# A change to a kernel

A Trainium2 kernel in raw Bass. Each change is traced through the code before it is run; then its result is given, and at the end why.

## The inputs

From the reference program:

~~~python
kernel_name = 'mk_metaformer_d1_conv_nchw512_r2_cfd832'
~~~

The reference program's inputs, by name, type and shape:

~~~text
x: float32 [128, 256, 9, 9]
L0_conv_alpha: float32 [1]
L0_conv_sa_key_w: float32 [256, 1, 3, 3]
L0_conv_sa_key_bn: float32 [4, 256]
L0_conv_sa_att_w1: float32 [256, 16, 1, 1]
L0_conv_sa_att_bn: float32 [4, 256]
L0_conv_sa_att_w2: float32 [32, 8, 1, 1]
L0_conv_sa_att_b2: float32 [32]
L0_conv_se_key_w: float32 [81, 1, 9]
L0_conv_se_key_b: float32 [81]
L0_conv_se_att_w1: float32 [81, 162]
L0_conv_se_att_bn: float32 [4, 81]
L0_conv_se_att_w2: float32 [9, 81]
L0_conv_se_att_b2: float32 [9]
L0_conv_se_val_w: float32 [256, 1, 3, 3]
L0_conv_se_val_b: float32 [256]
L0_ffn_Wr: float32 [8, 256]
L0_ffn_br: float32 [8]
L0_ffn_W1: float32 [8, 256, 512]
L0_ffn_b1: float32 [8, 512]
L0_ffn_W2: float32 [8, 512, 256]
L0_ffn_b2: float32 [8, 256]
~~~

## The kernel

This version passes the check below. Parts that the changes do not touch are left out, as marked.

~~~python
import concourse.bass as bass
from concourse import mybir
from contextlib import ExitStack
# ... lines 4 to 9 stand in the diff
G = 4
GROUPS = BS // G
PAIRS = GROUPS // 2
TOK = G * HW
SUB = TOK // 3
KB = HID // 128
QUAD = 4
QUADS = C // QUAD
DEPTH = 4
CHUNK = 32
TAP_ROWS = 64 + 11
WSCALE = 64.0
SLOTS = 256
REGION = BS * HW + SLOTS
TILES = -(-(2 * BS * HW + EXPERTS * (SLOTS - 1)) // (2 * SLOTS)) * 2
BAND0, BAND1 = 132, 160
# ... lines 26 to 33 stand in the diff
    fp32, fp16, bf16 = mybir.dt.float32, mybir.dt.float16, mybir.dt.bfloat16
    ALU, ACT, AX = mybir.AluOpType, mybir.ActivationFunctionType, mybir.AxisListType
    ctx = ExitStack()
    with ctx:
        def sb(name, shape, dt=fp32):
            return ctx.enter_context(nc.sbuf_tensor(name, shape, dt))
        def sem(name):
            return ctx.enter_context(nc.semaphore(name))
        def dram(name, shape):
            return nc.dram_tensor(name, shape, fp32, kind="Internal").ap()
        xn_d, k1_d, v_d, ks_d = (dram(n, [BS, C * HW]) for n in ("xn_d", "k1_d", "v_d", "ks_d"))
        rows_d = dram("rows_d", [EXPERTS * REGION + SLOTS, C])
        y_d = dram("y_d", [TILES * SLOTS, C])
        u_d = dram("u_d", [HW, 128, 136])
        ident_s = sb("ident_s", [128, 128])
# ... lines 49 to 54 left out
        se_ab = sb("se_ab", [HW, 3])
# ... lines 56 to 58 left out
        sa_ab = sb("sa_ab", [128, HALVES, 3])
# ... lines 60 to 68 left out
        big = sb("big", [128, C * HW])
        pool_ = sb("pool_", [128, C * HW])
        cursor = [0]
        def take(parts, *dims):
            n = 1
            for d in dims:
                n *= d
            a = pool_[0:parts, cursor[0]:cursor[0] + n]
            cursor[0] += n
            assert cursor[0] <= C * HW
            names = "abcde"[:len(dims)]
            if len(dims) > 1:
                a = a.rearrange(f"p ({' '.join(names)}) -> p {' '.join(names)}",
                                **{m: d for m, d in zip(names, dims)})
            return a
        aux = sb("aux", [128, 4608])
        aux_at = [0]
        def take_aux(parts, *dims, dt=fp32):
            n = 1
            for d in dims:
                n *= d
            words = n if dt != fp16 else n // 2
            a = aux[0:parts, aux_at[0]:aux_at[0] + words]
            aux_at[0] += words
            assert aux_at[0] <= 4608
            a = a if dt == fp32 else a.bitcast(dt)
            names = "abcde"[:len(dims)]
            if len(dims) > 1:
                a = a.rearrange(f"p ({' '.join(names)}) -> p {' '.join(names)}",
# ... lines 98 to 108 stand in the diff
        taps_s = take(11, 2, C)
        tapr_s = take(11, 2, C)
        taph_s = take(TAP_ROWS, C).bitcast(bf16).rearrange("p (v c) -> p v c", v=2)
# ... lines 112 to 121 stand in the diff
        a_s = take(HW + 1, 2, G, C)
        lg_s = take(128, G * 4, D)
        st_s = take(128, 4, G * 4)
        ap_s = take(128, G * 4, 15)
        t1_s = take(128, G * 4, 32)
        ar_s = take(128, G * 4, 16)
        arx_s = take(128, G * 4, 128)
        a0_s = take(128, G, BAND0)
        a1_s = take(128, G, BAND1)
        a2_s = take(128, HALVES, TOK)
        e_s = take(128, 2, HALVES, G, HW)
        sm_s = take(128, 2, 4, HALVES * G)
        cursor[0] = 0
        w1_s = take(128, EXPERTS * 2 * HID).bitcast(fp16).rearrange("p (s n) -> p s n", s=2)
        w2_s = take(128, EXPERTS * KB * C).bitcast(fp16).rearrange("p (s n) -> p s n", s=2)
        b2_s = take(128, EXPERTS * C)
        rin_s = take(128, 2, 2, C)
# ... lines 139 to 148 left out
        aux_at[0] = 0
        xf_s = take_aux(SUB, 2, 3, C)
        xs_s = take_aux(128, HALVES, TOK)
        bs_s = take_aux(SUB, 3, 10)
        pr_s = take_aux(SUB, 3, 4, EXPERTS)
        cmp_s = take_aux(SUB, 2, 3, EXPERTS * EXPERTS)
        hot_s = take_aux(SUB, 3, 3, EXPERTS)
        tot_s = take_aux(SUB, EXPERTS)
        at_s = take_aux(SUB, 3, EXPERTS)
        pick_s = take_aux(SUB, 4, 3, EXPERTS)
        aux_at[0] = 0
        tab_s = take_aux(1, 4, TILES)
        tcmp_s = take_aux(1, 2, TILES, EXPERTS)
        zero_s = take_aux(128, 2, C)
        step_s = take_aux(SUB, 2, GROUPS * 6)
        aux_at[0] = 0
        xh_s = take_aux(128, 2, 2, HALVES * SLOTS, dt=fp16)
        hf_s = take_aux(128, KB * SLOTS)
        hh_s = take_aux(128, 2, 2, KB, SLOTS, dt=fp16)
# ... lines 168 to 174 stand in the diff
                   whi_c wlo_c b2_in ones_v rm_p rw_c xs_c t1_p rl_p lgr_c var2_c ln_c rstd_c nmr_c probs_c ex2_c
                   tot_c tri_p xft_c idx_c sent0 sent1 scat0 scat1 base_c pad_out tab_r rin0 rin1 tt_p xhi_c xlo_c h_p gel_c
                   hhi_c hlo_c w2_p yo_c yst0 yst1 idx2_c gat0 gat1 mx0_c mix_c back_p fin_c out_s""".split()
        S = {n: sem(n) for n in names}
        def by_pixel(buf):
# ... lines 180 to 191 stand in the diff
                             (se_bn_s[:, :], se_bn), (sa_w1_s[:, :, :, :], sa_w1), (sa_w2_s[:, :, :], sa_w2),
                             (sa_bn_s[:, :, :], sa_bn), (sa_b2_s[:, :], sa_b2), (router_s[:, :, :], router),
                             (router_bias_s[:, :], router_bias), (lower_s[:, :], lower), (b1_s[:, :], ffn_b1),
                             (before_s[:, :], before),
                             (region_s[:, :], region_start), (turn_s[:, :], turn), (kb_s[:, :], key_bias)):
# ... lines 197 to 217 stand in the diff
                    cols = bass.ds(q * (QUAD * HW), QUAD * HW)
                    for dst, src, made in ((v_d, v_s, "v_c"), (ks_d, ks_s, "ks_c")):
# ... lines 220 to 227 stand in the diff
                    rows = bass.ds(g * G, G)
                    if not first:
                        sp.wait_ge(S["se1_p"], 2 * g - 2)
                    for k, src in enumerate((xn_d, k1_d)):
                        sp.dma_start(kq_s[:, par, k],
                                     src[rows, :].rearrange("b (i j) -> i b j", j=C)).then_inc(S[f"kq_in{par}"], 16)
                    if not first:
                        sp.wait_ge(S["t_c"], g - 1 + CREDIT)
                    for dst, src, come in ((kc_s, ks_d, "c_in"), (xc_s, xn_d, "c_in"), (kr_s, k1_d, "rk_in"),
                                           (xr_s, x, "rk_in")):
                        for h in range(HALVES):
                            sp.dma_start(dst[:, par, h],
                                         src[rows, h * 128 * HW:(h + 1) * 128 * HW]
                                         .rearrange("b (c p) -> c b p", p=HW)).then_inc(S[f"{come}{par}"], 16)
            load_pair(0, first=True)
            with sp.Fori(1, PAIRS) as i:
                load_pair(i)
            sp.wait_ge(S["x1_c"], GROUPS + CREDIT)
            sp.dma_start(b2_s, bass.AP(ffn_b2.tensor, 0, [[0, 128], [1, EXPERTS * C]])).then_inc(S["b2_in"], 16)
# ... lines 247 to 275 left out
            with sp.Fori(1, TILES // 2 - 1) as i:
                for par in range(2):
# ... lines 278 to 280 left out
                    sp.wait_ge(S["yo_c"], t - 1 + CREDIT)
                    store_rows(t - 2, par)
            for t in range(TILES - 4, TILES):
                sp.wait_ge(S["yo_c"], t + 1 + CREDIT)
                store_rows(t, t % 2)
            with sp.Fori(0, GROUPS) as g:
                sp.wait_ge(S["fin_c"], g + 1 + CREDIT)
                for h in range(HALVES):
                    sp.dma_start(out[bass.ds(g * G, G), h * 128 * HW:(h + 1) * 128 * HW]
                                 .rearrange("b (c p) -> c b p", p=HW),
                                 big[:, bass.ds(g * (HALVES * TOK) + h * TOK, TOK)]
                                 .rearrange("c (b p) -> c b p", p=HW)).then_inc(S["out_s"], 16)
            sp.wait_ge(S["out_s"], 16 * HALVES * GROUPS)
# ... lines 294 to 316 stand in the diff
                pe.wait_ge(S["pt_c"], q - 1 + CREDIT)
                for c in range(QUAD):
                    last = nc.tensor.matmul(ps[0:HW, 4 + par, c * BS:(c + 1) * BS], xq_s[:, par, c, :],
                                            ident_s[:, :], start=True, stop=True)
                last.then_inc(S["tq_p"], 1)
            per_chunk = CHUNK // QUAD
            with pe.Fori(0, C // CHUNK) as i:
                turn_quad(i * per_chunk, 0)
                pe.wait_ge(S["ks_c"], i * per_chunk + CREDIT)
                pe.wait_ge(S["tapc_c"], i + 1)
                for n in range(9):
# ... lines 328 to 331 left out
                    for m in range(9):
                        last = nc.tensor.matmul(flat[:, m * 2 * CHUNK:(m + 1) * 2 * CHUNK].rearrange("p (v c) -> p v c", v=2),
# ... lines 334 to 336 left out
                    last.then_inc(S["mb_p"], 1)
                for k in range(per_chunk):
# ... lines 339 to 344 left out
                    pe.wait_ge(S["pt_c"], q + 1 + CREDIT)
                    if k >= 2:
                        pe.wait_ge(S["ks_c"], q - 1 + CREDIT)
                    b0 = 6 if par == 0 else 2
                    for c in range(QUAD):
                        o = ps[:, b0 + c // 2, (c % 2) * 2 * HW:(c % 2 + 1) * 2 * HW]
                        last = nc.tensor.matmul(o, pt_s[:, par, c, :], m_s[:, k * QUAD + c, :, :]
                                                .rearrange("p v n -> p (v n)"), start=True, stop=True)
                    last.then_inc(S["cv_p"], 1)
            pe.wait_ge(S["phase_a"], 1)
            def keys(g, par, i, back):
# ... lines 356 to 360 left out
                for n in range(2):
                    for k in range(2):
                        last = nc.tensor.matmul(ps[0:HW, n, :], se_w1_s[:, k, :],
                                                kq_s[:, par, k, 2 * n:2 * n + 2, :].rearrange("p b j -> p (b j)"),
                                                start=k == 0, stop=k == 1)
                    last.then_inc(S["se1_p"], 1)
            def spatial_1(g, par, i):
                pe.wait_ge(S[f"c_in{par}"], 64 * (i + 1))
                pe.wait_ge(S["e_c"], g + CREDIT)
# ... lines 370 to 380 left out
            def tap_logits(g):
                pe.wait_ge(S["a_c"], 2 * g + 2)
                for j in range(G * 4):
                    last = nc.tensor.matmul(ps[:, 0, j * D:(j + 1) * D],
                                            a_s[:, j // 8, j % 8 // 2, (j % 2) * 128:(j % 2 + 1) * 128],
                                            se_w2_s[:, :], start=True, stop=True)
                last.then_inc(S["lg_p"], 1)
            def unmasked(g, par, i):
                pe.wait_ge(S["arx_c"], i)
                for n in range(2):
                    pe.wait_ge(S["msk_c"], 2 * g - 1 + n + CREDIT)
                    for b in range(2):
                        for h in range(HALVES):
                            last = nc.tensor.transpose(ps[:, 5 - n, b * C + h * 128:b * C + (h + 1) * 128],
                                                       arx_s[:, par * 8 + (2 * n + b) * 2 + h, :], ident_s[:, :])
                    last.then_inc(S["raw_p"], 1)
            def band(g, par, i):
                pe.wait_ge(S[f"v_in{par}"], 32 * i)
                pe.wait_ge(S["msk_c"], 2 * (g + 1) + CREDIT)
                pe.wait_ge(S["x1_c"], g + CREDIT)
                for b in range(G):
                    v0, v1 = vc_s[:, par, 0, b, :], vc_s[:, par, 1, b, :]
                    o = slice(b * HW, (b + 1) * HW)
                    nc.tensor.matmul(ps[:, 6, o], a0_s[:, b, 0:128], v0, start=True, stop=False,
                                     skip_group_check=True)
                    nc.tensor.matmul(ps[96:128, 6, o], a1_s[:, b, 0:32], v1, start=False, stop=True,
                                     skip_group_check=True)
                    nc.tensor.matmul(ps[:, 7, o], a1_s[:, b, 32:160], v1, start=True, stop=False,
                                     skip_group_check=True)
                    last = nc.tensor.matmul(ps[0:4, 7, o], a0_s[:, b, 128:132], v0, start=False, stop=True,
                                            skip_group_check=True)
                last.then_inc(S["band_p"], 1)
# ... lines 413 to 437 left out
            for h in range(HALVES):
                last = nc.tensor.matmul(ps[:, 2, 0:EXPERTS], ones_s[:, :], router_s[:, h, :], start=h == 0, stop=h == 1)
            last.then_inc(S["rm_p"], 1)
            pe.wait_ge(S["rw_c"], 1)
            with pe.Fori(0, GROUPS // 2) as i:
                for par in range(2):
# ... lines 444 to 446 left out
                    pe.wait_ge(S["xft_c"], g - 1 + CREDIT)
                    for s in range(3):
                        for h in range(HALVES):
                            last = nc.tensor.transpose(
                                ps[0:SUB, b0 + s // 2, (s % 2) * C + h * 128:(s % 2) * C + (h + 1) * 128],
                                xs_s[:, h, s * SUB:(s + 1) * SUB], ident_s[:, :])
                    last.then_inc(S["t1_p"], 1)
                    pe.wait_ge(S["lgr_c"], g + CREDIT)
                    for s in range(3):
                        for h in range(HALVES):
                            last = nc.tensor.matmul(ps[0:SUB, 2, s * EXPERTS:(s + 1) * EXPERTS],
                                                    xs_s[:, h, s * SUB:(s + 1) * SUB], router_s[:, h, :],
                                                    start=h == 0, stop=h == 1)
                    last.then_inc(S["rl_p"], 1)
# ... lines 461 to 464 left out
            def turn_rows(t, par, come, first=False):
                pe.wait_ge(S[f"rin{par}"], 16 * come)
                if not first:
                    pe.wait_ge(S["xlo_c"], t - 1)
                for h in range(HALVES):
                    for s in range(2):
                        last = nc.tensor.transpose(ps[:, par, h * SLOTS + s * 128:h * SLOTS + (s + 1) * 128],
                                                   rin_s[:, par, s, h * 128:(h + 1) * 128], ident_s[:, :])
                last.then_inc(S["tt_p"], 1)
            def up(t, par, first=False):
                e = pe.value_load(tabi_s[0:1, 1, bass.ds(t, 1)], min_val=0, max_val=EXPERTS - 1)
                pe.wait_ge(S["xlo_c"], t + 1)
                if not first:
                    pe.wait_ge(S["gel_c"], 4 * (t - 1) + CREDIT)
                pe.sem_inc(S["settle_p"], 1)
                for j in range(KB):
                    o = ps[:, 2 + 2 * par + j // 2, (j % 2) * SLOTS:(j % 2 + 1) * SLOTS]
                    n = 0
                    for k in range(HALVES):
                        for a, b in ((0, 0), (0, 1), (1, 0)):
                            last = nc.tensor.matmul(o, w1_s[:, a, bass.ds(e * (2 * HID) + (k * HID + j * 128), 128)],
# ... lines 486 to 488 left out
                    last.then_inc(S["h_p"], 1)
            def down(t, par):
                e = pe.value_load(tabi_s[0:1, 1, bass.ds(t, 1)], min_val=0, max_val=EXPERTS - 1)
                pe.wait_ge(S["hlo_c"], t + 1)
                pe.wait_ge(S["yo_c"], t - 1 + CREDIT)
                for s in range(2):
                    n = 0
                    for j in range(KB):
                        for a, b in ((0, 0), (0, 1), (1, 0)):
                            last = nc.tensor.matmul(ps[:, 6 + par, s * C:(s + 1) * C],
# ... lines 499 to 502 left out
                last.then_inc(S["w2_p"], 1)
# ... lines 504 to 517 left out
            with pe.Fori(0, GROUPS) as g:
                pe.wait_ge(S["mix_c"], g + 1)
                pe.wait_ge(S["fin_c"], g + CREDIT)
                for h in range(HALVES):
                    for s in range(3):
                        last = nc.tensor.transpose(ps[:, h, s * SUB:(s + 1) * SUB], mix_s[:, s, h * 128:(h + 1) * 128],
                                                   ident_s[0:SUB, 0:SUB])
                last.then_inc(S["back_p"], 1)
        @block.vector
        def _(dve):
            done = {"before": 0, "links": 0, "roots": 0}
            def link(ins):
                done["links"] += 1
                ins.then_inc(S["ch_d"], 1)
                dve.wait_ge(S["ch_d"], done["before"] + done["links"])
            def inverse_root(var, eps, scale, dst):
                nc.vector.tensor_scalar(dst, var, scale, eps, ALU.mult, ALU.add).then_inc(S["var_c"], 1)
# ... lines 535 to 541 stand in the diff
                link(nc.vector.tensor_tensor(ab[:, :, 0:1], ab[:, :, 0:1], gg, ALU.mult))
# ... lines 543 to 564 stand in the diff
            link(nc.vector.tensor_tensor(tapbn_s[:, 0, :], tapbn_s[:, 0, :], tapbn_s[:, 1, :], ALU.mult))
            link(nc.vector.tensor_scalar(tapbn_s[:, 0, :], tapbn_s[:, 0, :], taprow_s[:, 0:1], taprow_s[:, 1:2],
                                         ALU.mult, ALU.add))
            link(nc.vector.tensor_tensor(taps_s[:, 1, :], taps_s[:, 1, :], tapbn_s[:, 0, :], ALU.mult))
            for k in range(3):
                part = taph_s[32 * k:32 * k + 11]
                left = taps_s if k == 0 else tapr_s
                link(nc.vector.tensor_copy(part, left))
                if k < 2:
                    link(nc.vector.tensor_tensor(tapr_s, left, part, ALU.subtract))
            nc.vector.memset(pt_s[:, :, :, :], 1.0).then_inc(S["tab_c"], 1)
            with dve.Fori(0, C // CHUNK) as i:
                dve.wait_ge(S["mb_p"], i * 9 + CREDIT)
                nc.vector.tensor_copy(tapc_s[:, :, :], taph_s[:, :, bass.ds(i * CHUNK, CHUNK)]).then_inc(S["tapc_c"], 1)
                for n in range(1, 9, 2):
                    dve.wait_ge(S["mb_p"], i * 9 + n + 1 + CREDIT)
                    if n == 1:
                        dve.wait_ge(S["cv_p"], i * 8 + CREDIT)
                    flat = ps[0:HW + 1, 2:4, :].rearrange("p b n -> p (b n)")[:, 0:9 * 2 * CHUNK]
                    nc.vector.tensor_copy(m_s[:, :, :, n * 9:(n + 1) * 9].rearrange("p c v m -> p m v c"),
                                          flat.rearrange("p (m v c) -> p m v c", m=9, v=2)).then_inc(S["mb_e1"], 1)
                for k in range(CHUNK // QUAD):
                    q, par = i * (CHUNK // QUAD) + k, k % 2
                    dve.wait_ge(S["tq_p"], q + 1 + CREDIT)
# ... lines 589 to 596 stand in the diff
            dve.wait_ge(S["phase_a"], 1)
            def pixel_maximum(g, par):
                for h in range(HALVES):
                    dve.wait_ge(S["l2_p"], g * 2 + h + 1)
                    ins = nc.vector.reduce_max(sm_s[:, par, 0, h * G:(h + 1) * G],
                                               ps[:, 2 + h, 0:TOK].rearrange("p (b n) -> p b n", b=G), axis=AX.X)
                link(ins)
                bb = sa_b2_s[:, :].unsqueeze(2).to_broadcast([128, HALVES, G])
                m3 = sm_s[:, par].rearrange("p k (h b) -> p k h b", h=HALVES)
                link(nc.vector.tensor_tensor(m3[:, 1], m3[:, 0], bb, ALU.add))
                nc.vector.tensor_tensor(m3[:, 2], bb, m3[:, 1], ALU.subtract).then_inc(S["l2m_c"], 1)
            def mask_bands(g):
                for n in range(2):
                    dve.wait_ge(S["raw_p"], g * 2 + n + 1 + CREDIT)
                    raw = ps[:, 5 - n, :].rearrange("p (b c) -> p b c", b=2)
                    nc.vector.tensor_tensor(a0_s[:, 2 * n:2 * n + 2, :], raw[:, :, 0:BAND0],
                                            band_s[:, 0:BAND0].unsqueeze(1).to_broadcast([128, 2, BAND0]), ALU.mult)
                    nc.vector.tensor_tensor(a1_s[:, 2 * n:2 * n + 2, :], raw[:, :, BAND1_START:C],
                                            band_s[:, BAND0:].unsqueeze(1).to_broadcast([128, 2, BAND1]),
                                            ALU.mult).then_inc(S["msk_c"], 1)
            def x1_rows(g):
                return big[:, bass.ds(g * (HALVES * TOK), HALVES * TOK)]
            def without_band(g, par):
                dve.wait_ge(S["e_c"], g + 1 + CREDIT)
# ... lines 621 to 627 left out
                nc.vector.scalar_tensor_tensor(x1_rows(g), e_s[:, par].rearrange("p h b n -> p (h b n)"),
                                               alpha_s[:, 1:2], kr_s[:, par].rearrange("p h b n -> p (h b n)"),
                                               ALU.mult, ALU.add).then_inc(S["t_c"], 1)
            def add_band(g):
                dve.wait_ge(S["band_p"], g + 1 + CREDIT)
                dve.wait_ge(S["t_c"], g + 1 + CREDIT)
                rows = x1_rows(g).rearrange("p (h t) -> p h t", h=HALVES)
                nc.vector.tensor_tensor(rows, rows, ps[:, 6:8, 0:TOK], ALU.add).then_inc(S["x1_c"], 1)
            def tap_softmax(i):
                wide = [128, G * 4, D]
                dve.wait_ge(S["lg_p"], i + 1 + CREDIT)
                lg = ps[:, 0, 0:G * 4 * D].rearrange("p (j d) -> p j d", d=D)
                link(nc.vector.reduce_max(st_s[:, 0, :], lg, axis=AX.X))
                nc.vector.tensor_tensor(lg_s, lg, st_s[:, 0, :].unsqueeze(2).to_broadcast(wide),
                                        ALU.subtract).then_inc(S["lgs_c"], 1)
# ... lines 643 to 657 left out
                for r in range(1, 4):
                    ins = nc.vector.scalar_tensor_tensor(ar_s, t1_s[:, :, 16 - 4 * r:32 - 4 * r], rot_s[:, 4 + r:5 + r],
# ... lines 660 to 662 left out
                    else:
                        ins.then_inc(S["ar_c"], 1)
# ... lines 665 to 700 left out
            for h in range(HALVES):
                ins = nc.vector.scalar_tensor_tensor(router_s[:, h, :], ps[:, 2, 0:EXPERTS], -1.0 / C, router_s[:, h, :],
# ... lines 703 to 708 left out
            with dve.Fori(0, GROUPS // 2) as i:
                done["before"], done["links"] = i * (2 * per_r) + base, 0
                for par in range(2):
# ... lines 712 to 715 left out
                    for s in range(3):
                        ins = nc.vector.bn_stats(bs_s[:, s, 0:6], row[s])
                    link(ins)
                    dve.sem_inc(S["settle_v"], 1)
                    for s in range(3):
                        ins = nc.vector.bn_aggr(bs_s[:, s, 6:8], bs_s[:, s, 0:6])
# ... lines 722 to 729 left out
                    ins = nc.vector.tensor_tensor(pr_s[:, :, 0, :], lgt, bs_s[:, :, 8:9].to_broadcast([SUB, 3, EXPERTS]),
# ... lines 731 to 746 left out
                    for s in range(3):
# ... lines 748 to 750 left out
                        ins = nc.vector.tensor_tensor(eq[:, s], other, mine, ALU.is_equal)
# ... lines 752 to 759 left out
                    nc.vector.reduce_sum(tot_s[:, :], hot_s[:, 2].rearrange("p s e -> p e s"),
                                         axis=AX.X).then_inc(S["tot_c"], 1)
                    for k in range(2):
                        ins = nc.vector.tensor_tensor(pick_s[:, k], pr_s[:, :, 1, :], hot_s[:, k], ALU.mult)
                    link(ins)
                    for k in range(2):
                        ins = nc.vector.reduce_sum(wt_s[:, bass.ds(g * 6 + 3 * k, 3)], pick_s[:, k], axis=AX.X)
# ... lines 767 to 771 left out
                    for k in range(2):
                        ins = nc.vector.tensor_tensor(pick_s[:, 2 + k], at_s[:, :, :], hot_s[:, k], ALU.mult)
                    link(ins)
                    for k in range(2):
                        ins = nc.vector.reduce_sum(pos_s[:, bass.ds(g * 6 + 3 * k, 3)], pick_s[:, 2 + k], axis=AX.X)
                    link(ins)
                    dve.wait_ge(S[f"sent{par}"], i + CREDIT)
                    dve.sem_inc(S["settle_v"], 1)
# ... lines 780 to 821 left out
            dve.sem_inc(S["tab_r"], 1)
            def split_rows(t, par):
                dve.wait_ge(S["xhi_c"], t + 1)
                nc.vector.tensor_tensor(xh_s[:, par, 1, :], ps[:, par, :], xh_s[:, par, 0, :],
                                        ALU.subtract).then_inc(S["xlo_c"], 1)
            def split_hidden(t, par):
                dve.wait_ge(S["gel_c"], 4 * (t + 1) + CREDIT)
# ... lines 829 to 831 left out
                nc.vector.tensor_tensor(lo, hf_s, hi, ALU.subtract).then_inc(S["hlo_c"], 1)
            def scaled_rows(t, par, k):
                e = dve.value_load(tabi_s[0:1, 1, bass.ds(t, 1)], min_val=0, max_val=EXPERTS - 1)
                dve.wait_ge(S["w2_p"], t + 1 + CREDIT)
                dve.wait_ge(S[f"yst{par}"], 16 * k + CREDIT)
                nc.vector.scalar_tensor_tensor(yo_s[:, par], ps[:, 6 + par, :].rearrange("p (s c) -> p s c", s=2),
                                               1.0 / WSCALE, b2_s[:, bass.ds(e * C, C)].unsqueeze(1)
                                               .to_broadcast([128, 2, C]), ALU.mult, ALU.add).then_inc(S["yo_c"], 1)
# ... lines 840 to 851 left out
            def ask(g, par):
                dve.sem_inc(S["settle_v"], 1)
                nc.vector.tensor_copy(idx_s[:, par, :], pos_s[:, bass.ds(g * 6, 6)]).then_inc(S["idx2_c"], 1)
            def combine(g, par, come):
                dve.wait_ge(S[f"gat{par}"], 96 * come)
                dve.wait_ge(S["back_p"], g + CREDIT)
                dve.sem_inc(S["settle_v"], 1)
                w0, w1 = (wt_s[:, bass.ds(g * 6 + 3 * k, 3)].unsqueeze(2).to_broadcast([SUB, 3, C]) for k in range(2))
                nc.vector.tensor_tensor(mix_s[:, :, :], got_s[:, par, 0:3, :], w0, ALU.mult).then_inc(S["mx0_c"], 1)
                nc.vector.tensor_tensor(got_s[:, par, 3:6, :], got_s[:, par, 3:6, :], w1, ALU.mult).then_inc(S["mx0_c"], 1)
                dve.wait_ge(S["mx0_c"], 2 * g + 2)
                nc.vector.tensor_tensor(mix_s[:, :, :], mix_s[:, :, :], got_s[:, par, 3:6, :],
                                        ALU.add).then_inc(S["mix_c"], 1)
                dve.wait_ge(S["mix_c"], g + 1)
            def finish(g):
                x1 = big[:, bass.ds(g * (HALVES * TOK), HALVES * TOK)].rearrange("p (h t) -> p h t", h=HALVES)
                dve.wait_ge(S["back_p"], g + 1 + CREDIT)
                nc.vector.tensor_tensor(x1, x1, ps[:, 0:2, 0:TOK], ALU.add).then_inc(S["fin_c"], 1)
            ask(0, 0)
            ask(1, 1)
            with dve.Fori(0, GROUPS // 2 - 1) as i:
                for par in range(2):
                    combine(i * 2 + par, par, i + 1)
                    ask(i * 2 + par + 2, par)
                    finish(i * 2 + par)
            for g in range(GROUPS - 2, GROUPS):
                combine(g, g % 2, g // 2 + 1)
# ... lines 879 to 894 stand in the diff
            with act.Fori(0, C // CHUNK) as i:
                for n in range(0, 9, 2):
                    act.wait_ge(S["mb_p"], i * 9 + n + 1 + CREDIT)
                    if n == 0:
                        act.wait_ge(S["cv_p"], i * 8 + CREDIT)
                    flat = ps[0:HW + 1, 0:2, :].rearrange("p b n -> p (b n)")[:, 0:9 * 2 * CHUNK]
                    nc.scalar.activation(m_s[:, :, :, n * 9:(n + 1) * 9].rearrange("p c v m -> p m v c"),
                                         flat.rearrange("p (m v c) -> p m v c", m=9, v=2), ACT.Copy).then_inc(S["mb_e0"], 1)
                for k in range(CHUNK // QUAD):
                    q, par = i * (CHUNK // QUAD) + k, k % DEPTH
                    b0 = 6 if k % 2 == 0 else 2
                    act.wait_ge(S["cv_p"], q + 1 + CREDIT)
                    act.wait_ge(S[f"st_v{par}"], 32 * (i * (CHUNK // QUAD // DEPTH) + k // DEPTH) + CREDIT)
                    cv = ps[:, b0:b0 + 2, 0:4 * HW].rearrange("p k (c v n) -> p k c v n", c=2, v=2)
                    nc.scalar.activation(v_s[:, par].rearrange("p (k c) n -> p k c n", k=2), cv[:, :, :, 0, :],
                                         ACT.Copy).then_inc(S["v_c"], 1)
                    nc.scalar.activation(ks_s[:, par].rearrange("p (k c) n -> p k c n", k=2), cv[:, :, :, 1, :],
                                         ACT.Relu).then_inc(S["ks_c"], 1)
            act.wait_ge(S["phase_a"], 1)
            with act.Fori(0, PAIRS) as i:
                for par in range(2):
                    g = i * 2 + par
                    act.wait_ge(S["lg_p"], i + CREDIT)
                    for n in range(2):
                        act.wait_ge(S["se1_p"], g * 2 + n + 1)
                        nc.scalar.activation(a_s[0:HW, par, 2 * n:2 * n + 2, :].rearrange("p b j -> p (b j)"),
                                             ps[0:HW, n, :], ACT.Relu, bias=se_ab[:, 1:2],
                                             scale=se_ab[:, 0:1]).then_inc(S["a_c"], 1)
                    for h in range(HALVES):
                        act.wait_ge(S["sa1_p"], g * 2 + h + 1)
                        nc.scalar.activation(a2_s[:, h, :], ps[:, 2 + h, 0:TOK], ACT.Relu, bias=sa_ab[:, h, 1:2],
                                             scale=sa_ab[:, h, 0:1]).then_inc(S["a2_c"], 1)
                    act.wait_ge(S["l2m_c"], g + 1)
                    act.wait_ge(S["t_c"], g - 1 + CREDIT)
                    for h in range(HALVES):
                        for b in range(G):
                            j = h * G + b
                            ins = nc.scalar.activation(e_s[:, par, h, b, :], ps[:, 2 + h, b * HW:(b + 1) * HW], ACT.Exp,
                                                       bias=sm_s[:, par, 2, j:j + 1], accum_out=sm_s[:, par, 3, j:j + 1])
                    ins.then_inc(S["e_c"], 1)
# ... lines 935 to 937 left out
                act.wait_ge(S["raw_p"], 4 * i + CREDIT)
                nc.scalar.activation(arx_s.rearrange("p j (t n) -> p j t n", n=16),
                                     ar_s.unsqueeze(2).to_broadcast([128, G * 4, 8, 16]),
                                     ACT.Copy).then_inc(S["arx_c"], 1)
            act.wait_ge(S["x1_c"], GROUPS + CREDIT)
            with act.Fori(0, GROUPS // 2) as i:
                for par in range(2):
                    g = i * 2 + par
                    b0 = 4 * par
                    act.wait_ge(S["rl_p"], g + CREDIT)
                    nc.scalar.activation(xs_s[:, :, :].rearrange("p h t -> p (h t)"),
                                         big[:, bass.ds(g * (HALVES * TOK), HALVES * TOK)], ACT.Copy).then_inc(S["xs_c"], 1)
# ... lines 950 to 952 left out
                    nc.scalar.activation(bs_s[:, :, 8:9], bs_s[:, :, 8:9], ACT.Exp, scale=-0.5).then_inc(S["rstd_c"], 1)
# ... lines 954 to 957 left out
                    for s in range(3):
                        ins = nc.scalar.activation(xf_s[:, par, s, :], ps[0:SUB, b0 + s // 2, (s % 2) * C:(s % 2 + 1) * C],
                                                   ACT.Identity, bias=bs_s[:, s, 9:10], scale=bs_s[:, s, 8:9])
                    ins.then_inc(S["xft_c"], 1)
            act.wait_ge(S["tab_r"], 1)
            def high_rows(t, par, first=False):
# ... lines 964 to 966 left out
                nc.scalar.activation(xh_s[:, par, 0, :], ps[:, par, :], ACT.Copy).then_inc(S["xhi_c"], 1)
            def gelu(t, par, first=False):
# ... lines 969 to 971 left out
                for j in range(KB):
                    act.wait_ge(S["h_p"], 4 * t + j // 2 * 2 + 2)
                    nc.scalar.activation(hf_s[:, j * SLOTS:(j + 1) * SLOTS],
                                         ps[:, 2 + 2 * par + j // 2, (j % 2) * SLOTS:(j % 2 + 1) * SLOTS], ACT.Gelu,
                                         bias=b1_s[:, bass.ds(e * KB + j, 1)], scale=1.0 / WSCALE).then_inc(S["gel_c"], 1)
# ... lines 977 to 986 left out
        def _(pool):
            for n in CREDITED:
                pool.sem_inc(S[n], CREDIT)
            pool.wait_ge(S["w_in"], W_IN)
            def settle():
                pool.sem_inc(S["settle_g"], 1)
# ... lines 993 to 1053 left out
    for part in range(3):
# ... lines 1055 to 1064 left out
    before = (r[:, None] < r[None]).astype(np.float32)
# ... lines 1066 to 1070 left out
def kernel(**inputs):
# ... lines 1072 to 1076 left out
    toep, bands, rot, rows, lower, before, region, tiles = _shape_constants(np)
    f = np.float32
    taps = np.zeros((11, 2, C), f)
    taps[0:9, 0] = i["conv_se_val_w"].reshape(C, 9).T
    taps[10, 0] = i["conv_se_val_b"]
    taps[0:9, 1] = i["conv_sa_key_w"].reshape(C, 9).T
    taps[9, 1] = i["conv_sa_key_bn"][2]
    taps[10, 1] = i["conv_sa_key_bn"][1]
    tap_bn = np.ascontiguousarray(np.broadcast_to(i["conv_sa_key_bn"][[0, 3]], (11, 2, C)))
# ... lines 1086 to 1125 left out
~~~

## The check

Each version is built for the chip and then run in the instruction-level simulator with its race detector on. The run must end, and the outputs must be finite and agree with the reference within bounds. A version can fail by a data race, a semaphore race, a deadlock, NaN or inf, wrong values, a read of memory that it has not written, or a refusal by the build. The simulator fills memory that was never written with NaN and refuses most reads of bytes that still belong to an earlier tile.

## Change 1, to the kernel above

~~~diff
--- before.py
+++ after.py
@@ -4,6 +4,8 @@
 BS, C, H, W = 128, 256, 9, 9
 HW = H * W
 HALVES = C // 128
+PIX = 3
+PIX_TURNS = HW // PIX
 D = 9
 EXPERTS, HID = 8, 512
 BN_EPS, LN_C_EPS, LN_T_EPS = 1e-5, 1e-6, 1e-5
@@ -26,8 +28,9 @@
 ZLEN = 264
 BAND1_START = 96
 CREDIT = 2
-CREDITED = """k1_c k1_ev v_c ks_c pt_c e_c x1_c fin_c gel_c cv_p mb_p tr_c tq_p st_v0 st_v1 st_v2 st_v3 lg_p raw_p msk_c t_c band_p
-              w2_p xft_c lgr_c rl_p sent0 sent1 yst0 yst1 yo_c back_p""".split()
+CREDITED = """k1_c k1_ev tr_c xt_c xb_c v_c ks_c pt_c e_c x1_c fin_c gel_c cv_p mb_p tq_p st_v0 st_v1
+              st_v2 st_v3 lg_p raw_p msk_c t_c band_p w2_p xft_c lgr_c rl_p sent0 sent1 yst0 yst1 yo_c
+              back_p""".split()
 def metaformer_kernel(nc, x, taps, tap_bn, tap_rows, toeplitz_mask, ident, band_masks, rot_masks, zstrings,
                       key_bias, se_w1, se_bn, se_w2, sa_w1, sa_bn, sa_w2, sa_b2, alpha, router, router_bias,
                       lower, before, region_start, turn, ffn_w1, ffn_b1, ffn_w2, ffn_b2, out):
@@ -98,11 +101,13 @@
                                 **{m: d for m, d in zip(names, dims)})
             return a
         stats = take_aux(128, 4, HW)
-        u_s = take_aux(128, 3, 136)
-        xp_s = take_aux(128, 3, C)
-        xt_s = take_aux(128, 3, C)
+        u_s = take_aux(128, 2, PIX, 136)
+        xp_s = take_aux(128, 2, PIX, C)
+        xt_s = take_aux(128, 2, PIX, C)
         kb_s = take_aux(128, HW)
         ps = ctx.enter_context(nc.psum_tensor("ps", [128, 8, 512], fp32))
+        cursor[0] = 0
+        bn_s = take(128, HW, 2 * HALVES, 3)
         cursor[0] = 0
         mask_s = take(TAP_ROWS, HW * (HW + 1) // 2).bitcast(bf16).rearrange("p (m n) -> p m n", n=HW + 1)
         m_s = take(HW + 1, CHUNK, 2, HW)
@@ -112,10 +117,12 @@
         tapc_s = take(TAP_ROWS, CHUNK).bitcast(bf16).rearrange("p (v c) -> p v c", v=2)
         tapbn_s = take(11, 2, C)
         taprow_s = take(11, 2)
-        xq_s = take(128, 2, QUAD, HW)
-        pt_s = take(HW + 1, 2, QUAD, BS)
-        v_s = take(128, DEPTH, QUAD, HW)
-        ks_s = take(128, DEPTH, QUAD, HW)
+        assert cursor[0] <= C * HW // 2
+        aux_at[0] = 0
+        xq_s = take_aux(128, 2, QUAD, HW)
+        pt_s = take_aux(HW + 1, 2, QUAD, BS)
+        v_s = take_aux(128, DEPTH, QUAD, HW)
+        ks_s = take_aux(128, DEPTH, QUAD, HW)
         cursor[0] = 0
         kq_s = take(HW, 2, 2, G, C)
         xc_s, vc_s, kc_s, xr_s, kr_s = (take(128, 2, HALVES, G, HW) for _ in range(5))
@@ -168,7 +175,7 @@
         aux_at[0] = 0
         got_s = take_aux(SUB, 2, 6, C)
         mix_s = take_aux(SUB, 3, C)
-        names = """tapc_c settle_g settle_v settle_p var_c root_c win_out w_in x_in norm xn_out k1_out u_in xp_c
+        names = """tapc_c settle_g settle_v settle_p var_c root_c win_out w_in x_in0 x_in1 norm xn_out k1_out0 k1_out1 u_in0 u_in1 xp_c xb_c
                    tr_c xt_c k1_c k1_ev tab_in tab_c xq_c rk_in0 rk_in1 mb_p mb_e0 mb_e1 tq_p pt_c cv_p
                    v_c ks_c r1_c st_v0 st_v1 st_v2 st_v3 ch_d ch_g kq_in0 kq_in1 c_in0 c_in1 v_in0 v_in1 t_c se1_p a_c lg_p lgs_c ex_c ar_c
                    arx_c raw_p msk_c sa1_p a2_c l2_p l2m_c e_c band_p x1_c phase_a wst_in0 wst_in1
@@ -180,12 +187,13 @@
             return buf[:, :].rearrange("b (c p) -> b p c", p=HW)
         def by_channel(buf):
             return buf[:, :].rearrange("b (c p) -> b c p", p=HW)
-        chan = 8
         W_IN = 16 * 19
         block = ctx.enter_context(nc.Block())
         @block.sync
         def _(sp):
-            sp.dma_start(big[:, :], x).then_inc(S["x_in"], 16)
+            half = C * HW // 2
+            for h in range(HALVES):
+                sp.dma_start(big[:, h * half:(h + 1) * half], x[:, h * half:(h + 1) * half]).then_inc(S[f"x_in{h}"], 16)
             n = 0
             for dst, src in ((ident_s[:, :], ident), (band_s[:, :], band_masks), (rot_s[:, :], rot_masks),
                              (alpha_s[:, 0:1], alpha), (se_w1_s[:, :, :], se_w1), (se_w2_s[:, :], se_w2),
@@ -197,21 +205,24 @@
                 sp.dma_start(dst, src).then_inc(S["w_in"], 16)
                 n += 1
             assert 16 * n == W_IN
-            sp.wait_ge(S["norm"], 1)
-            sp.dma_start(xn_d, big[:, :]).then_inc(S["xn_out"], 16)
             window = bass.AP(zstrings.tensor, 127, [[ZLEN, HW], [-1, 128], [1, 136]])
             sp.dma_start(u_d, window).then_inc(S["win_out"], 16)
             sp.wait_ge(S["win_out"], 16)
-            with sp.Fori(0, HW // 3) as i:
-                sp.wait_ge(S["k1_c"], i + CREDIT)
-                src = u_d[bass.ds(i * 3, 3), :, :].rearrange("t c j -> c t j")
-                sp.dma_start(u_s[:, :, :], src).then_inc(S["u_in"], 16)
-            sp.wait_ge(S["k1_ev"], HW // 3 + CREDIT)
-            sp.dma_start(k1_d, pool_[:, :]).then_inc(S["k1_out"], 16)
-            sp.wait_ge(S["k1_out"], 16)
-            sp.wait_ge(S["xn_out"], 16)
-            for dst, src in ((mask_s.bitcast(mybir.dt.uint16), toeplitz_mask), (taps_s, taps), (tapbn_s, tap_bn), (taprow_s, tap_rows)):
+            def load_bands(i, par):
+                sp.wait_ge(S["k1_c"], i - 1 + CREDIT)
+                src = u_d[bass.ds(i * PIX, PIX), :, :].rearrange("t c j -> c t j")
+                sp.dma_start(u_s[:, par], src).then_inc(S[f"u_in{par}"], 16)
+            with sp.Fori(0, PIX_TURNS // 2) as i:
+                for par in range(2):
+                    load_bands(i * 2 + par, par)
+            load_bands(PIX_TURNS - 1, 0)
+            sp.wait_ge(S["k1_ev"], PIX_TURNS + CREDIT)
+            sp.dma_start(k1_d[:, 0:half], pool_[:, 0:half]).then_inc(S["k1_out0"], 16)
+            sp.wait_ge(S["k1_out0"], 16)
+            for dst, src in ((mask_s.bitcast(mybir.dt.uint16), toeplitz_mask), (taps_s, taps), (tapbn_s, tap_bn),
+                             (taprow_s, tap_rows)):
                 sp.dma_start(dst, src).then_inc(S["tab_in"], 16)
+            sp.wait_ge(S["xb_c"], PIX_TURNS + CREDIT)
             with sp.Fori(0, QUADS // DEPTH) as i:
                 for k in range(DEPTH):
                     q = i * DEPTH + k
@@ -220,8 +231,14 @@
                         sp.wait_ge(S[made], q + 1 + CREDIT)
                         sp.dma_start(dst[:, cols].rearrange("b (c p) -> b c p", p=HW),
                                      src[:, k]).then_inc(S[f"st_v{k}"], 16)
+                part = bass.ds(i * (DEPTH * QUAD * HW), DEPTH * QUAD * HW)
+                sp.dma_start(xn_d[:, part], big[:, part]).then_inc(S["xn_out"], 16)
+                part = bass.ds(i * (DEPTH * QUAD * HW // 2) + half, DEPTH * QUAD * HW // 2)
+                sp.dma_start(k1_d[:, part], pool_[:, part]).then_inc(S["k1_out1"], 16)
             for k in range(DEPTH):
                 sp.wait_ge(S[f"st_v{k}"], 32 * (QUADS // DEPTH) + CREDIT)
+            sp.wait_ge(S["xn_out"], 16 * (QUADS // DEPTH))
+            sp.wait_ge(S["k1_out1"], 16 * (QUADS // DEPTH))
             def load_pair(i, first=False):
                 for par in range(2):
                     g = i * 2 + par
@@ -294,23 +311,32 @@
         @block.tensor
         def _(pe):
             pe.wait_ge(S["w_in"], W_IN)
-            pb = 2
-            with pe.Fori(0, HW // 3) as i:
+            def turn_pixels(i, par):
                 pe.wait_ge(S["xp_c"], i + 1)
-                for k in range(3):
+                pe.wait_ge(S["xt_c"], i - 1 + CREDIT)
+                for k in range(PIX):
                     for h in range(HALVES):
-                        last = nc.tensor.transpose(ps[:, k, h * 128:(h + 1) * 128],
-                                                   xp_s[:, k, h * 128:(h + 1) * 128], ident_s[:, :])
+                        at = (k % 2) * C + h * 128
+                        last = nc.tensor.matmul(ps[:, 2 * par + k // 2, at:at + 128], xp_s[:, par, k, h * 128:(h + 1) * 128],
+                                                ident_s[:, :], start=True, stop=True)
                 last.then_inc(S["tr_c"], 1)
-                pe.wait_ge(S["u_in"], 16 * (i + 1))
-                pe.wait_ge(S["xt_c"], i + 1)
-                pe.wait_ge(S["k1_ev"], i + CREDIT)
-                for k in range(3):
-                    nc.tensor.matmul(ps[:, 3 + k, 0:132], xt_s[:, k, 0:128], u_s[:, k, 4:136],
+            def convolve_pixels(i, par, come):
+                pe.wait_ge(S[f"u_in{par}"], 16 * come)
+                pe.wait_ge(S["xt_c"], i + 1 + CREDIT)
+                pe.wait_ge(S["k1_ev"], i - 1 + CREDIT)
+                for k in range(PIX):
+                    b, at = 4 + 2 * par + k // 2, (k % 2) * C
+                    nc.tensor.matmul(ps[:, b, at:at + 132], xt_s[:, par, k, 0:128], u_s[:, par, k, 4:136],
                                      start=True, stop=False, skip_group_check=True)
-                    last = nc.tensor.matmul(ps[:, 3 + k, 124:256], xt_s[:, k, 128:256], u_s[:, k, 0:132],
-                                            start=False, stop=True, skip_group_check=True)
+                    last = nc.tensor.matmul(ps[:, b, at + 124:at + 256], xt_s[:, par, k, 128:256],
+                                            u_s[:, par, k, 0:132], start=False, stop=True, skip_group_check=True)
                 last.then_inc(S["k1_c"], 1)
+            turn_pixels(0, 0)
+            with pe.Fori(0, PIX_TURNS // 2) as i:
+                for par in range(2):
+                    turn_pixels(i * 2 + par + 1, 1 - par)
+                    convolve_pixels(i * 2 + par, par, i + 1)
+            convolve_pixels(PIX_TURNS - 1, 0, PIX_TURNS // 2 + 1)
             pe.wait_ge(S["tab_c"], 1)
             def turn_quad(q, par):
                 pe.wait_ge(S["xq_c"], q + 1)
@@ -535,7 +561,51 @@
                 done["roots"] += 1
                 dve.wait_ge(S["root_c"], done["roots"])
                 link(nc.vector.reciprocal(dst, dst))
+            run = 9
+            for h in range(HALVES):
+                dve.wait_ge(S[f"x_in{h}"], 16)
+                with dve.Fori(0, HW // run) as i:
+                    for k in range(run):
+                        nc.vector.bn_stats(bn_s[:, bass.ds(i * run + k, 1), 2 * h:2 * h + 2, :]
+                                           .rearrange("p n e s -> p (n e s)"),
+                                           by_pixel(big)[:, bass.ds(i * run + k, 1), h * 128:(h + 1) * 128]
+                                           .rearrange("p n c -> p (n c)"))
+                    dve.sem_inc(S["settle_v"], 1)
+            mean, rstd, nmr = (stats[:, k, :] for k in range(3))
+            means, spreads = bn_s[:, :, :, 1], bn_s[:, :, :, 2]
+            four = [128, HW, 2 * HALVES]
+            link(nc.vector.reduce_sum(mean, means, axis=AX.X))
+            link(nc.vector.tensor_scalar(mean, mean, 1.0 / (2 * HALVES), None, ALU.mult))
+            link(nc.vector.tensor_tensor(means, means, mean.unsqueeze(2).to_broadcast(four), ALU.subtract))
+            link(nc.vector.tensor_tensor(means, means, means, ALU.mult))
+            link(nc.vector.scalar_tensor_tensor(spreads, spreads, 2.0 * HALVES / C, means, ALU.mult, ALU.add))
+            link(nc.vector.reduce_sum(rstd, spreads, axis=AX.X))
+            inverse_root(rstd, LN_C_EPS, 1.0 / (2 * HALVES), rstd)
+            nc.vector.scalar_tensor_tensor(nmr, mean, -1.0, rstd, ALU.mult, ALU.mult).then_inc(S["norm"], 1)
             dve.wait_ge(S["w_in"], W_IN)
+            def xn_back(i, par):
+                dve.wait_ge(S["xp_c"], i + 1)
+                dve.sem_inc(S["settle_v"], 1)
+                nc.vector.tensor_copy(by_pixel(big)[:, bass.ds(i * PIX, PIX), :], xp_s[:, par]).then_inc(S["xb_c"], 1)
+            def k1_out(i, par):
+                dve.wait_ge(S["k1_c"], i + 1 + CREDIT)
+                for k in range(0, PIX, 2):
+                    n = min(2, PIX - k)
+                    ins = nc.vector.tensor_tensor(by_pixel(pool_)[:, bass.ds(i * PIX + k, n), :],
+                                                  ps[:, 4 + 2 * par + k // 2, 0:n * C].rearrange("p (k c) -> p k c", k=n),
+                                                  kb_s[:, bass.ds(i * PIX + k, n)].unsqueeze(2).to_broadcast([128, n, C]),
+                                                  ALU.add)
+                ins.then_inc(S["k1_ev"], 1)
+            xn_back(0, 0)
+            xn_back(1, 1)
+            with dve.Fori(0, PIX_TURNS // 2 - 1) as i:
+                for par in range(2):
+                    k1_out(i * 2 + par, par)
+                    xn_back(i * 2 + par + 2, par)
+            k1_out(PIX_TURNS - 3, 0)
+            xn_back(PIX_TURNS - 1, 0)
+            k1_out(PIX_TURNS - 2, 1)
+            k1_out(PIX_TURNS - 1, 0)
             for p, ab in ((se_bn_s[:, :].unsqueeze(1), se_ab[:, :].unsqueeze(1)), (sa_bn_s, sa_ab)):
                 gg, bb, mm, vv = (p[:, :, k:k + 1] for k in range(4))
                 inverse_root(vv, BN_EPS, 1.0, ab[:, :, 0:1])
@@ -543,22 +613,6 @@
                 link(nc.vector.tensor_tensor(ab[:, :, 2:3], ab[:, :, 0:1], mm, ALU.mult))
                 link(nc.vector.tensor_tensor(ab[:, :, 1:2], bb, ab[:, :, 2:3], ALU.subtract))
             link(nc.vector.tensor_scalar(alpha_s[:, 1:2], alpha_s[:, 0:1], -1.0, 1.0, ALU.mult, ALU.add))
-            dve.wait_ge(S["x_in"], 16)
-            link(nc.vector.reduce_sum(stats[:, 0, :], by_pixel(big), axis=AX.X))
-            link(nc.vector.tensor_scalar(stats[:, 0, :], stats[:, 0, :], 1.0 / C, None, ALU.mult))
-            link(nc.vector.tensor_tensor(by_channel(big), by_channel(big),
-                                         stats[:, 0, :].unsqueeze(1).to_broadcast([128, C, HW]), ALU.subtract))
-            link(nc.vector.tensor_tensor(by_channel(pool_), by_channel(big), by_channel(big), ALU.mult))
-            link(nc.vector.reduce_sum(stats[:, 1, :], by_pixel(pool_), axis=AX.X))
-            inverse_root(stats[:, 1, :], LN_C_EPS, 1.0 / C, stats[:, 1, :])
-            nc.vector.tensor_tensor(by_channel(big), by_channel(big),
-                                    stats[:, 1, :].unsqueeze(1).to_broadcast([128, C, HW]),
-                                    ALU.mult).then_inc(S["norm"], 1)
-            with dve.Fori(0, HW // 3) as i:
-                dve.wait_ge(S["k1_c"], i + 1 + CREDIT)
-                nc.vector.tensor_tensor(by_pixel(pool_)[:, bass.ds(i * 3, 3), :], ps[:, 3:6, 0:C],
-                                        kb_s[:, bass.ds(i * 3, 3)].unsqueeze(2).to_broadcast([128, 3, C]),
-                                        ALU.add).then_inc(S["k1_ev"], 1)
             dve.wait_ge(S["tab_in"], 64)
             link(nc.vector.memset(taph_s, 0.0))
             inverse_root(tapbn_s[:, 1, :], BN_EPS, 1.0, tapbn_s[:, 1, :])
@@ -589,8 +643,8 @@
                     dve.wait_ge(S["cv_p"], q - 1 + CREDIT)
                     nc.vector.tensor_copy(pt_s[0:HW, par, :, :].rearrange("p c b -> p (c b)"),
                                           ps[0:HW, 4 + par, :]).then_inc(S["pt_c"], 1)
-            for k in range(DEPTH):
-                dve.wait_ge(S[f"st_v{k}"], 32 * (QUADS // DEPTH) + CREDIT)
+            dve.wait_ge(S["k1_out1"], 16 * (QUADS // DEPTH))
+            dve.wait_ge(S["cv_p"], QUADS + CREDIT)
             link(nc.vector.memset(a_s[:, :, :], 1.0))
             link(nc.vector.memset(ap_s[:, :, :], 0.0))
             nc.vector.memset(t1_s[:, :, :], 0.0).then_inc(S["phase_a"], 1)
@@ -879,16 +933,36 @@
                 finish(g)
         @block.scalar
         def _(act):
-            for n, v in enumerate((se_ab[:, 0:1], sa_ab[:, :, 0:1], stats[:, 1, :])):
-                act.wait_ge(S["var_c"], n + 1)
+            act.wait_ge(S["var_c"], 1)
+            nc.scalar.activation(stats[:, 1, :], stats[:, 1, :], ACT.Sqrt).then_inc(S["root_c"], 1)
+            def normalise(i, par):
+                act.wait_ge(S["tr_c"], i - 1 + CREDIT)
+                act.wait_ge(S["xb_c"], i - 1 + CREDIT)
+                for k in range(PIX):
+                    at = bass.ds(i * PIX + k, 1)
+                    ins = nc.scalar.activation(xp_s[:, par, k:k + 1, :], by_pixel(big)[:, at, :], ACT.Identity,
+                                               bias=stats[:, 2, at], scale=stats[:, 1, at])
+                ins.then_inc(S["xp_c"], 1)
+            def transposed(i, par):
+                act.wait_ge(S["tr_c"], i + 1 + CREDIT)
+                act.wait_ge(S["k1_c"], i - 1 + CREDIT)
+                nc.scalar.activation(xt_s[:, par].rearrange("p k c -> p (k c)"),
+                                     ps[:, 2 * par:2 * par + 2, :].rearrange("p b n -> p (b n)")[:, 0:PIX * C],
+                                     ACT.Copy).then_inc(S["xt_c"], 1)
+            act.wait_ge(S["norm"], 1)
+            normalise(0, 0)
+            normalise(1, 1)
+            with act.Fori(0, PIX_TURNS // 2 - 1) as i:
+                for par in range(2):
+                    transposed(i * 2 + par, par)
+                    normalise(i * 2 + par + 2, par)
+            transposed(PIX_TURNS - 3, 0)
+            normalise(PIX_TURNS - 1, 0)
+            transposed(PIX_TURNS - 2, 1)
+            transposed(PIX_TURNS - 1, 0)
+            for n, v in enumerate((se_ab[:, 0:1], sa_ab[:, :, 0:1])):
+                act.wait_ge(S["var_c"], n + 2)
                 nc.scalar.activation(v, v, ACT.Sqrt).then_inc(S["root_c"], 1)
-            act.wait_ge(S["norm"], 1)
-            with act.Fori(0, HW // 3) as i:
-                act.wait_ge(S["tr_c"], i + CREDIT)
-                nc.scalar.activation(xp_s[:, :, :], by_pixel(big)[:, bass.ds(i * 3, 3), :], ACT.Copy).then_inc(S["xp_c"], 1)
-                act.wait_ge(S["tr_c"], i + 1 + CREDIT)
-                act.wait_ge(S["k1_c"], i + CREDIT)
-                nc.scalar.activation(xt_s[:, :, :], ps[:, 0:3, 0:C], ACT.Copy).then_inc(S["xt_c"], 1)
             act.wait_ge(S["var_c"], 4)
             nc.scalar.activation(tapbn_s[:, 1, :], tapbn_s[:, 1, :], ACT.Sqrt).then_inc(S["root_c"], 1)
             act.wait_ge(S["tab_c"], 1)
~~~

### Trace

1. Hunks in order.
   - Constants: `PIX = 3`, `PIX_TURNS = 27`; `xt_c` and `xb_c` join the credited semaphores.
   - Allocation: `u_s`, `xp_s`, `xt_s` doubled in `aux`; `bn_s` laid over `pool_`; `xq_s`, `pt_s`, `v_s`, `ks_s` moved from `pool_` to `aux`, with an assert that the rest ends in the lower half of `pool_`.
   - Names: `x_in0/1`, `k1_out0/1`, `u_in0/1`, `xb_c`.
   - Sync queue: x arrives in halves; bands are double-buffered; half of k1 is stored early, while the rest and xn are stored inside the conv loop.
   - Tensor: `turn_pixels` on banks 0-3, `convolve_pixels` on banks 4-7.
   - Vector: statistics by `bn_stats`, then `xn_back` and `k1_out`; the end of phase A waits on `k1_out1` and `cv_p`.
   - Scalar: `normalise`, `transposed`, and the order of the roots.

2. Space. First `aux` layout: stats 324, u 816, xp 1536, xt 1536, kb 81, so 4293 of 4608. Second: xq 648, pt 1024, v 1296, ks 1296, so 4264. `pool_` lower part: mask 3321, m 5184, taps 512, tapr 512, taph 256, tapc 32, tapbn 512, taprow 2, so 10331 against 10368. All asserts hold. `bn_s` takes 972 words.

3. Statistics values. Each `bn_stats` over 128 channels gives six numbers, two triples of 64 elements each. The code takes entry 1 as mean and entry 2 as a summed squared deviation. `2.0 * HALVES / C` is 1/64, so the spread becomes a variance; adding squared mean deviations, summing four and scaling by 1/4 gives the variance over 256. If entry 2 is count times variance, this is exact. The Trainium skill does not give that layout, but the algebra fits only it.

4. Is the last `bn_stats` ordered before `reduce_sum(mean, means)`? The loop ends with `dve.sem_inc(S["settle_v"], 1)` and no wait follows. The Trainium skill's Vector page says the pipeline flush does not make a same-engine read-after-write safe and a semaphore, or one intervening op, is needed. An increment handled by the sequencer alone is not a completion signal, by the PSUM page. Whether `sem_inc` here drains the engine is not printed. Its name, and `dve.sem_inc(S["tab_r"], 1)` used as a bare signal for tables that Scalar then relies on, suggest that it does. This stays the open risk. The later steps of the chain are all `link`ed.

5. Roots. `inverse_root(rstd, ...)` is now the first, so `var_c` becomes 1 and Scalar takes the root of `stats[:, 1, :]`. The next two wait for `n + 2`, giving 2 and 3, and tapbn waits for 4. Vector performs them in that order after the pixel loops, as does Scalar. `norm` follows `nmr`, and Scalar waits for it.

6. Pixel pipeline, turn 0. `normalise(0)` needs `tr_c >= 1` and `xb_c >= 1`, met by the credit 2. `turn_pixels(0)` needs `xp_c >= 1` and `xt_c >= 1`. `transposed(0)` needs `tr_c >= 3`, so the real increment. `convolve_pixels(0)` needs `xt_c >= 3`, `u_in0 >= 16`, `k1_ev >= 1`. `k1_out(0)` needs `k1_c >= 3`.
   Turn 2: `normalise(2)` needs `tr_c >= 3` and `xb_c >= 3`, so slot 0 was both turned and copied back. `turn_pixels(2)` needs `xt_c >= 3`, so banks 0-1 were read. `transposed(2)` needs `k1_c >= 3`, so `xt_s` slot 0 is free. `convolve_pixels(2)` needs `k1_ev >= 3`, so banks 4-5 are free.
   Last: Scalar and Vector loops cover 0..23, tails 24, 25, 26. Tensor's loop convolves 0..25 and the tail 26 with `come` 14, matching 13 even loads plus one.

7. Can the queues lock? Vector places `k1_out(j)` before `xn_back(j + 2)`, and of Vector's work Scalar's `normalise(j + 2)` needs only `xn_back(j)`. `k1_out(j)` needs conv j, which needs `transposed(j)` and turn j+1, hence `normalise(j + 1)`. Every arrow points to an earlier turn. No cycle. Each credited increment comes after a wait that already saw the credit, so no early increment can stand in for it.

8. PSUM. Turn k uses bank `2 * par + k // 2`, so pixels 0 and 1 share a bank; identity matmul gives the transpose and nothing accumulates. In convolution, pixel 1's `start=True` clears the bank's bits, but pixel 0's group has finished. Columns 124-131 have bits set and accumulate; 132-255 are clear and overwrite. Tensor writes the other parity's banks while Scalar and Vector read, so no collision.

9. Can `xn_back` overwrite x still to be read? It writes pixels of turn i after `xp_c >= i + 1`, and Scalar's later reads are other pixels. The addresses interleave but are disjoint, as they are for the `m_s` writes of Scalar and Vector. `k1_out` overwrites `bn_s` only after the linked reductions.

10. Overlay of `aux`. `pt_s`'s memset on Vector follows `k1_out(26)`, whose `k1_c` proves Tensor finished with `xp_s`, `xt_s`, `u_s`; the stats reads ended before it. `v_s` and `ks_s` are written by Scalar after `tab_c`. The writer of `xq_s` is left out; its waits are not seen.

11. Stores. k1's lower half waits `k1_ev >= 29` and completes before tables overwrite it. xn parts of 1296 columns times 16 cover 20736; k1 parts of 648 times 16 cover 10368. `xb_c >= 29` guards xn. Phase B's `a_s` starts at 4096 + 6480 = 10576, in the upper half; Vector waits `k1_out1 >= 256`. The sync queue waits for both stores before `load_pair`, and x1 writes to `big` depend on those loads. The dropped `st_v` waits on Vector guarded buffers that now sit in `aux`, which the sync queue still waits for.

12. Operands: `bn_stats` reads SBUF, `k1_out` has one PSUM tensor, bias and scale are `[128, 1]`. Nothing illegal appears.

13. The riskiest new access is the read of `bn_s` after the loops, closed only by `dve.sem_inc(S["settle_v"], 1)` if that settles the engine. A failure there would be a data race. The double-buffered waits all count correctly, so the forecast is a pass.

Verdict before the run: it passes the check (chance of passing: 75 in 100).

### Result

The version failed with a data race.

~~~text
RaceCondition: Single-core race (core 0)
READ(pool_) without proper synchronization with prior op WRITE(pool_) which is DVE instruction #1, but this READ is only synchronized with DVE instructions through #0.
Prior Instruction I-2232 : DVE BNStats out=[dt.float32@pool__set:R[DVE_tmp_2243][[20736, 128], [1, 6]]] in=[dt.float32@big_set:R[DVE_tmp_2237][[20736, 128], [81, 128]]] 
Current Instruction I-2514 : DVE TensorReduce out=[dt.float32@aux_set:[[4608, 128], [1, 81]]] in=[dt.float32@pool__set+1:[[20736, 128], [12, 81], [3, 4]]] op=AluOpType.add axis=AxisListType.X  update:S[ch_d]++1
~~~

## Trying a fix

Steps 4 and 13 already found this: Vector instruction #1, the `BNStats` write to `pool_` (`bn_s`), is unordered before the `TensorReduce` read, synchronized only through #0. `settle_v` signals no completion; the last `bn_stats` of each turn must increment a semaphore that is then awaited.

~~~diff
--- before.py
+++ after.py
@@ -176,5 +176,5 @@
         got_s = take_aux(SUB, 2, 6, C)
         mix_s = take_aux(SUB, 3, C)
-        names = """tapc_c settle_g settle_v settle_p var_c root_c win_out w_in x_in0 x_in1 norm xn_out k1_out0 k1_out1 u_in0 u_in1 xp_c xb_c
+        names = """tapc_c settle_g settle_v settle_p var_c root_c win_out w_in x_in0 x_in1 bn_c norm xn_out k1_out0 k1_out1 u_in0 u_in1 xp_c xb_c
                    tr_c xt_c k1_c k1_ev tab_in tab_c xq_c rk_in0 rk_in1 mb_p mb_e0 mb_e1 tq_p pt_c cv_p
                    v_c ks_c r1_c st_v0 st_v1 st_v2 st_v3 ch_d ch_g kq_in0 kq_in1 c_in0 c_in1 v_in0 v_in1 t_c se1_p a_c lg_p lgs_c ex_c ar_c
@@ -567,12 +567,14 @@
                 with dve.Fori(0, HW // run) as i:
                     for k in range(run):
-                        nc.vector.bn_stats(bn_s[:, bass.ds(i * run + k, 1), 2 * h:2 * h + 2, :]
-                                           .rearrange("p n e s -> p (n e s)"),
-                                           by_pixel(big)[:, bass.ds(i * run + k, 1), h * 128:(h + 1) * 128]
-                                           .rearrange("p n c -> p (n c)"))
+                        ins = nc.vector.bn_stats(bn_s[:, bass.ds(i * run + k, 1), 2 * h:2 * h + 2, :]
+                                                 .rearrange("p n e s -> p (n e s)"),
+                                                 by_pixel(big)[:, bass.ds(i * run + k, 1), h * 128:(h + 1) * 128]
+                                                 .rearrange("p n c -> p (n c)"))
+                    ins.then_inc(S["bn_c"], 1)
                     dve.sem_inc(S["settle_v"], 1)
             mean, rstd, nmr = (stats[:, k, :] for k in range(3))
             means, spreads = bn_s[:, :, :, 1], bn_s[:, :, :, 2]
             four = [128, HW, 2 * HALVES]
+            dve.wait_ge(S["bn_c"], HALVES * (HW // run))
             link(nc.vector.reduce_sum(mean, means, axis=AX.X))
             link(nc.vector.tensor_scalar(mean, mean, 1.0 / (2 * HALVES), None, ALU.mult))
~~~

Each half makes nine turns, so `bn_c` reaches 18 only when the last `bn_stats` has completed, and the reduction waits for exactly that. Signalling on the last of a run follows the kernel's own `link(ins)` pattern. No `ch_d` count moves and no space is taken; one semaphore is added. The remaining risk is a later fault, most likely where the unprinted Pool queue writes the moved `xq_s`. Chance of passing: 77 in 100.

The patched version passed the check.

The run confirms the cure: the reduction now waits for `bn_c` to reach 18. It says nothing of a chip, on which the patched version was not run. Nothing of the change is given up. "must increment" of each turn is too strong: in a strict FIFO queue, signalling the last `bn_stats` of all would do. The `settle_v` increment stays, with no printed wait on it. The forecast's risk at `xq_s` was a guess at left-out lines.

## Why change 1 failed

The rule is the check's own: a read must be synchronized with the write, even on one queue. Before the change the write of `by_channel(pool_)` was a `link`, so its completion was awaited before `reduce_sum` read it.

The Trainium skill's Vector engine page says that the flush after an op does not make a same-engine read-after-write safe without a semaphore or an intervening op; it measured the tail of a just-written tile read stale. Here the last `bn_stats` directly precedes the reduction, which reads that op's two means last of its 324 elements; whether a chip would read them stale is not run.

The trace in hindsight. Step 4 found the two statements, though it asked only about the last `bn_stats` where the message names #1, and then went wrong at "Its name, and `dve.sem_inc(S["tab_r"], 1)` used as a bare signal". That the increment drains the engine was inferred from a name and one other use. The printed code showed the difference: `link` puts `then_inc` on the instruction and then waits, and in the router code a `link(ins)` stands before `dve.sem_inc(S["settle_v"], 1)`, so the increment there does not stand alone. Step 13 kept the condition "if that settles the engine" and forecast a pass without settling it.

Step 4's "The later steps of the chain are all `link`ed" is not exact: the `tensor_scalar` in `inverse_root` signals `var_c` and the write of `nmr` signals `norm`, and Scalar waits for both before it reads the results. Step 7's "Every arrow points to an earlier turn" is false as written, since the same step has conv j need turn j+1; there is still no cycle, because turn j+1 does not need conv j.

To carry over. When a change adds one or more Vector instructions followed by a Vector read of their output, look for a `then_inc` on the last writer, or on a later Vector compute instruction, and a wait that covers it before the read, or for an explicit drain. A bare `sem_inc` with no wait on it does not order the pair, and a wait on it would not be enough by itself: an increment that the sequencer handles alone does not show that the writer has completed.
